# A change to a kernel

A Trainium2 kernel in raw Bass. Each change is traced through the code before it is run; then its result is given, and at the end why.

## The inputs

From the reference program:

~~~python
kernel_name = 'mk_gps_d1_gnn_r32_f3b2b7'
~~~

The reference program's inputs, by name, type and shape:

~~~text
x: float32 [3125, 256]
src: int32 [50000]
dst: int32 [50000]
edge_attr_64: float32 [50000, 64]
L0_gnn_W_fc: float32 [256, 256]
L0_gnn_W_e: float32 [64, 256]
L0_gnn_attn_h: float32 [8, 32]
L0_gnn_attn_e: float32 [8, 32]
L0_gnn_attn_t: float32 [8, 32]
L0_gnn_bias: float32 [8, 32]
L0_mix_Wqkv: float32 [768, 256]
L0_mix_bqkv: float32 [768]
L0_mix_Wproj: float32 [256, 256]
L0_mix_bproj: float32 [256]
L0_mix_temperature: float32 [1, 8, 1, 1]
L0_ffn_W_gat: float32 [256, 16]
L0_ffn_att_src: float32 [4, 4]
L0_ffn_att_dst: float32 [4, 4]
L0_ffn_b_gat: float32 [16]
L0_ffn_ln_gamma: float32 [16]
L0_ffn_ln_beta: float32 [16]
L0_ffn_W1: float32 [4, 256, 512]
L0_ffn_b1: float32 [4, 512]
L0_ffn_W2: float32 [4, 512, 256]
L0_ffn_b2: float32 [4, 256]
L0_ffn_edge_index: int32 [2, 32768]
~~~

## The kernel

This version passes the check below. Parts that the changes do not touch are left out, as marked.

~~~python
from contextlib import ExitStack
import concourse.bass as bass
from concourse import mybir
F32 = mybir.dt.float32
BF16 = mybir.dt.bfloat16
I32 = mybir.dt.int32
ALU = mybir.AluOpType
ACT = mybir.ActivationFunctionType
AX_X = mybir.AxisListType.X
RMAX = bass.bass_isa.ReduceOp.max
P = 128
N = 3125
T = (N + P - 1) // P
NT = T * P
C = 256
CB = C // P
H, D = 8, 32
HALF = H // CB
E = 50000
K4 = 4
GE = K4 * P
G1 = (E + GE - 1) // GE
# ... lines 23 to 32 left out
SC = float(D) ** 0.25
# ... lines 34 to 65 left out
def prepare(nc, io, keep, edge, dram):
    with ExitStack() as ctx:
# ... lines 68 to 82 left out
        vare, rstd, half = sb("vare", [P, T]), sb("rstd", [P, T]), sb("half", [P, T])
# ... lines 84 to 87 left out
        dsti, dstf, dstb = sb("dsti", [P, G1, K4], I32), sb("dstf", [P, G1, K4]), sb("dstb", [P, G1, K4])
        red, redall = sb("red", [P, H2X]), sb("redall", [P, H2X])
        rbase, rball = sb("rbase", [P, G1]), sb("rball", [P, G1])
        basef = sb("basef", [P, G1])
        ee = sb("ee", [P, T * PAIRS * 2, H])
        dri, drf, drb = sb("dri", [G1, GE], I32), sb("drf", [G1, GE]), sb("drb", [G1, GE])
        rowbase, relrow = sb("rowbase", [G1, 1]), sb("relrow", [G1, GE], BF16)
# ... lines 95 to 158 left out
        def _(pool):
# ... lines 160 to 171 left out
            for h in range(HALF):
# ... lines 173 to 180 left out
            for h in range(HALF):
# ... lines 182 to 199 left out
        def _(v):
# ... lines 201 to 203 left out
            for n, vec in enumerate((ah, at)):
                step(v.tensor_tensor(prod[:], wf[:, :, 0:C], vec[:].unsqueeze(1).broadcast_to([P, CB, C]), ALU.mult))
                step(v.tensor_reduce(wf[:, :, C + n * H:C + n * H + H],
                                     prod[:].rearrange("p c (h d) -> p c h d", h=H), AX_X, ALU.add))
            step(v.tensor_tensor(prod[:, 0, :], we[:], ae[:], ALU.mult))
            step(v.tensor_reduce(wee[:], prod[:, 0, :].rearrange("p (h d) -> p h d", h=H), AX_X, ALU.add))
# ... lines 210 to 219 left out
            v.tensor_scalar(vare[:], mv[:, :, 1], EPS_LN, None, ALU.add).then_inc(var_made, 1)
            step(v.tensor_copy(dstf[:], dsti[:]))
            step(v.tensor_scalar(dstb[:], dstf[:], 0.0, FAR, ALU.is_lt, ALU.mult))
            step(v.tensor_tensor(dstb[:], dstb[:], dstf[:], ALU.add))
# ... lines 224 to 227 left out
            step(v.tensor_tensor(drb[:], drb[:], drf[:], ALU.add))
# ... lines 229 to 250 left out
            step(v.tensor_tensor(edge.rel[:], dstf[:], basef[:].unsqueeze(2).broadcast_to([P, G1, K4]), ALU.subtract))
# ... lines 252 to 259 left out
            step(v.tensor_tensor(bound[:], redall[:, 0:H], redall[:, H:H2X], ALU.add))
            v.tensor_tensor(arg[:, :, 0, :], ehet[:, :, 0:H], wide(redall[:, 0:H]), ALU.subtract).then_inc(args_made, 1)
            step(v.tensor_tensor(arg[:, :, 1, :], et, wide(bound[:]), ALU.add))
# ... lines 263 to 306 left out
        def _(act):
# ... lines 308 to 334 left out
            act.activation(edge.e12[:, :, 0:H], ee[:, 0:G1 * K4, :], ACT.Exp).then_inc(e_ready, 1)
            act.activation(edge.e12[:, :, H:H2X], ee[:, 0:G1 * K4, :], ACT.Exp, scale=0.2).then_inc(e_ready, 1)
def attend(nc, io, keep, edge, dram):
    with ExitStack() as ctx:
# ... lines 339 to 344 left out
        idx = sb("idx", [P, G1 * K4], I32)
# ... lines 346 to 357 left out
        sq = sb("sq", [P, C])
        ss = [sb(f"ss{b}", [P, H]) for b in range(3)]
        rn = [sb(f"rn{b}", [P, H]) for b in range(3)]
        mhalf, rq = sb("mhalf", [P, H]), sb("rq", [P, H])
        both = sb("both", [P, 3 * C + H * TAIL])
        vt = [both[:, b * C:(b + 1) * C] for b in range(3)]
        tail = both[:, 3 * C:3 * C + H * TAIL].rearrange("p (h d) -> p h d", h=H)
        rec = both[:, 0:2 * C].rearrange("p (c n) -> p c n", c=CB)
        rem = rec
        mixT = both[:, 2 * C:4 * C].rearrange("p (c n) -> p c n", c=CB)
        phi = sb("phi", [P, 16 * H * D])
        kv = sb("kv", [P, CB, 4, P])
        kv16, kvlin, gram = sb("kv16", [P, CB, P]), sb("kvlin", [P, CB, P]), sb("gram", [P, CB, P])
        ksum, vsum = sb("ksum", [P, CB]), sb("vsum", [P, CB])
        farw, s1, s2 = sb("farw", [P, CB, 16]), sb("s1", [P, D]), sb("s2", [P, D])
        qn = sb("qn", [P, C])
        parts = [sb(f"part{n}", [P, CB, 2 * P], BF16) for n in range(3)]
        stack = [sb(f"stack{b}", [3 * D, H, 2 * P], BF16) for b in range(2)]
        qTs = [wqkv[:, :, C:2 * C], wqkv[:, :, 2 * C:3 * C]]
        psE, psP, psG = psum("psE"), psum("psP"), psum("psG")
        psS = [psum(f"psS{b}") for b in range(2)]
        acc = [psum("psKA"), psum("psKB")]
        accT = psum("psKC")
        psQ, psN = acc, accT
        dup = psG[:, 0:H * DUP].rearrange("p (h d) -> p h d", h=H)
        weight = psG[:, H * DUP:H * DUP + K4 * H].rearrange("p (k h) -> p k h", k=K4)
        feat = phi[:].rearrange("p (d h i) -> p h d i", d=16, h=H)
        ring = phi[:].rearrange("p (s j n) -> p s j n", s=8, j=2)
        diag = phi[:, 3584:3584 + P]
        kvt = phi[:, 0:1024].rearrange("p (c f) -> p c f", c=CB)
        twice = phi[:, 1024:1024 + 960].rearrange("p (d i) -> p d i", d=15)
        skew = bass.AP(phi[:].tensor, 1024 + 31, [[16 * H * D, P], [1, D], [63, 15]])
        loaded, filled, b_made, v_step, p_step = (sem("loaded"), sem("filled"), sem("b_made"), sem("v_step"),
                                                  sem("p_step"))
        idx_loaded = sem("idx_loaded")
        rel_loaded = [sem(f"rel_loaded{b}") for b in range(3)]
        etw_loaded = [sem(f"etw_loaded{b}") for b in range(3)]
        got_rows = [sem(f"got_rows{b}") for b in range(3)]
        ohT_made, et_found, et_taken = sem("ohT_made"), sem("et_found"), sem("et_taken")
        msg_made, scattered, added = sem("msg_made"), sem("scattered"), sem("added")
        projected, squared, ss_made, rn_made, rn_used = (sem("projected"), sem("squared"), sem("ss_made"),
                                                         sem("rn_made"), sem("rn_used"))
        phi_made, k_summed = sem("phi_made"), sem("k_summed")
        kv_laid, kv_turned, kv_copied = sem("kv_laid"), sem("kv_turned"), sem("kv_copied")
        qn_made, q_turned, q_copied, split_step, split_made, stacked = (
            sem("qn_made"), sem("q_turned"), sem("q_copied"), sem("split_step"), sem("split_made_q"), sem("stacked"))
        paired, pair_squared, valued = sem("paired"), sem("pair_squared"), sem("valued")
        gram_done, wq_made, norm_summed, mix_made, out_summed, x_added = (
            sem("gram_done"), sem("wq_made"), sem("norm_summed"), sem("mix_made"), sem("out_summed"), sem("x_added"))
# ... lines 407 to 412 stand in the diff
            return P * min(2, T - 2 * b)
        def tiles(b):
            return range(2 * b, min(T, 2 * b + 2))
        STACKS = 16 * 3 * HALF
        def head_of(r):
            return r // 8 * HALF + r % HALF, r % 8 // HALF * 2
        def chunk_of(i):
            return i // STEPS * 5 + i % STEPS // 4
        def slots_at(step):
            return range(step * QG // (NB * STEPS), (step + 1) * QG // (NB * STEPS))
        def slot_of(step):
            return KG + 1 + step * QG // (NB * STEPS)
        @block.sync
        def _(sp):
            sp.dma_start(idx[:], io["src"]).then_inc(idx_loaded, 16)
            def load(g):
                if g >= 3:
                    sp.wait_ge(ohT_made, g - 2)
                sp.dma_start(rel[g % 3][:], dram.rel[g:g + 1, :].broadcast_to([P, GE])).then_inc(rel_loaded[g % 3], 16)
                if g >= 3:
# ... lines 433 to 438 stand in the diff
            sp.dma_start(phi[:, 0:3 * C], io["bqkv"].broadcast_to([P, 3 * C])).then_inc(loaded, 16)
# ... lines 440 to 446 stand in the diff
            pool.wait_ge(p_step, 1)
            pool.wait_ge(idx_loaded, 16)
            def gather(g):
                if g >= 3:
                    pool.wait_ge(msg_made, g - 2)
                for k in range(K4):
                    col = g * K4 + k
                    pool.indirect_dma_start(out=got[g % 3][:, k, :], out_offset=None, in_=dram.table,
                                            in_offset=bass.IndirectOffsetOnAxis(ap=idx[:, col:col + 1], axis=0)
                                            ).then_inc(got_rows[g % 3], 16)
            def inverse_norm(n):
                pool.wait_ge(ss_made, n + 1)
                if n >= 3:
                    pool.wait_ge(rn_used, n - 2)
                pool.tensor_tensor(rn[n % 3][:], ss[n % 3][:], mhalf[:], ALU.pow).then_inc(rn_made, 1)
            norms_after = {0: [0], 1: [1], KG - 1: [T], KG + 1: [T + 1], KG + 3: [T + 2, T + 3]}
# ... lines 463 to 469 stand in the diff
                    inverse_norm(n)
        @block.vector
        def _(v):
            count = [0]
            def step(ins):
                ins.then_inc(v_step, 1)
                count[0] += 1
                return count[0]
            def need(n):
                v.wait_ge(v_step, n)
            def seq(ins):
                need(step(ins))
            def turn(g):
                v.wait_ge(rel_loaded[g % 3], 16 * (g // 3 + 1))
                if g >= 2:
                    v.wait_ge(et_found, g - 1)
                v.tensor_scalar(ohT[g % 2][:], rel[g % 3][:], keep.lane[:], None, ALU.is_equal).then_inc(ohT_made, 1)
            def one_hot(g):
                if g >= 2:
                    v.wait_ge(scattered, g - 1)
                step(v.tensor_tensor(oh[g % 2][:], keep.iota[:].unsqueeze(1).broadcast_to([P, K4, WN]),
                                     edge.rel[:, g, :].unsqueeze(2).broadcast_to([P, K4, WN]), ALU.is_equal))
            def edges(g):
                gb = got[g % 3]
                v.wait_ge(got_rows[g % 3], 16 * K4 * (g // 3 + 1))
                step(v.tensor_tensor(fac[:], gb[:, :, C:TF], edge.e12[:, g * K4:g * K4 + K4, :], ALU.mult))
                v.wait_ge(et_found, g + 1)
                v.tensor_reduce(tb[:], psE[:, 0:K4 * 3 * H2X].rearrange("p (k a r) -> p k r a", k=K4, a=3), AX_X, ALU.add
                                ).then_inc(et_taken, 1)
                if g + 2 < G1:
                    turn(g + 2)
                need(count[0])
                v.wait_ge(et_taken, g + 1)
                s = step(v.tensor_tensor(fac[:], fac[:], tb[:], ALU.mult))
                need(s)
                if g >= 2:
                    v.wait_ge(scattered, g - 1)
                s = step(v.tensor_tensor(msg[g % 2][:, :, C:C + H], fac[:, :, 0:H], fac[:, :, H:H2X], ALU.max))
                by = msg[g % 2][:, :, C:C + H]
                if g < KG:
                    by = weight
                    s = step(v.tensor_tensor(by, fac[:, :, 0:H], fac[:, :, H:H2X], ALU.max))
                need(s)
                v.tensor_tensor(msg[g % 2][:, :, 0:C].rearrange("p k (h d) -> p k h d", d=D),
                                gb[:, :, 0:C].rearrange("p k (h d) -> p k h d", d=D),
                                by.unsqueeze(3).broadcast_to([P, K4, H, D]),
                                ALU.mult).then_inc(msg_made, 1)
                if g >= 1:
                    add_window(g - 1)
                if g + 1 < G1:
                    one_hot(g + 1)
            def add_window(g):
# ... lines 522 to 526 left out
                v.tensor_tensor(to, to, psS[g % 2][:, 0:3 * WN].rearrange("p (c n) -> p c n", c=3), ALU.add
                                ).then_inc(added, 1)
            def sum_squares(n):
                floor = EPS_N ** 2 if n < T else (EPS_N / SC) ** 2
                v.wait_ge(squared, n + 1)
                if n >= 3:
                    v.wait_ge(rn_made, n - 2)
                seq(v.tensor_reduce(ss[n % 3][:], sq[:].rearrange("p (h d) -> p h d", h=H), AX_X, ALU.add))
                v.tensor_scalar(ss[n % 3][:], ss[n % 3][:], floor, None, ALU.max).then_inc(ss_made, 1)
            def features(t):
# ... lines 537 to 547 left out
                window = bass.AP(psG[:].tensor, 0, [[512, P], [DUP, H], [1, 16], [1, D]])
# ... lines 549 to 574 left out
            v.tensor_scalar(temp[:], temp[:], SC, None, ALU.mult).then_inc(b_made, 1)
            sum_squares(0)
            sum_squares(1)
            for t in range(T):
# ... lines 579 to 581 left out
                sum_squares(t + 2)
            v.wait_ge(k_summed, T)
            step(v.memset(diag[:], 0.0))
            def lay(half):
                step(v.tensor_scalar(farw[:, half, :], accT[:, half * TAIL:half * TAIL + 16], 0.5 * SC ** 2, None,
                                     ALU.mult))
                seq(v.tensor_scalar(kvt[:, half, :], acc[half][:], 0.5 * SC ** 2, None, ALU.mult))
# ... lines 589 to 591 left out
                seq(v.tensor_reduce(s1[:], kvt[:, half, D:512].rearrange("p (d i) -> p i d", i=D), AX_X, ALU.add))
                seq(v.tensor_reduce(s2[:], skew, AX_X, ALU.add))
                seq(v.tensor_tensor(s1[:], s1[:], s2[:], ALU.add))
                seq(v.tensor_tensor(s1[:].rearrange("p (a i) -> p a i", a=2), s1[:].rearrange("p (a i) -> p a i", a=2),
                                    farw[:, half, :].unsqueeze(1).broadcast_to([P, 2, 16]), ALU.add))
                v.tensor_tensor(kvt[:, half, 0:D], kvt[:, half, 0:D], s1[:], ALU.subtract).then_inc(kv_laid, 1)
            def copy_back(n, to, col):
                v.wait_ge(kv_turned, n + 1)
                v.tensor_copy(to, psG[:, col * P:col * P + P]).then_inc(kv_copied, 1)
# ... lines 601 to 606 left out
            edges(KG)
# ... lines 608 to 611 left out
            for half in range(CB):
                at = CB * TAIL + half * (D + 1)
                for h in range(HALF):
                    step(v.tensor_scalar(gram[D * h:D * h + D, half, D * h:D * h + D], accT[D * h:D * h + D, at:at + D],
                                         0.5 * SC ** 2 / N, None, ALU.mult))
                step(v.tensor_scalar(ksum[:, half:half + 1], accT[:, at + D:at + D + 1], SC ** 3 / N, None, ALU.mult))
                step(v.tensor_scalar(vsum[:, half:half + 1], accT[:, (half + 1) * TAIL - 1:(half + 1) * TAIL], SC ** 4,
                                     None, ALU.mult))
                for h in range(HALF):
                    hh = HALF * half + h
                    last = v.tensor_copy(diag[D * h:D * h + D, 16 * hh:16 * hh + 16], farw[D * h:D * h + D, half, :])
                last.then_inc(kv_laid, 1)
                copy_back(8 + 2 * half, kv16[:, half, :], 0)
                seq(v.memset(diag[:], 0.0))
                for h in range(HALF):
                    last = v.tensor_scalar(diag[D * h:D * h + D, D * h:D * h + D],
                                           accT[D * h:D * h + D, half * TAIL + 16:half * TAIL + 16 + D],
                                           SC ** 3, None, ALU.mult)
                last.then_inc(kv_laid, 1)
                copy_back(9 + 2 * half, kvlin[:, half, :], 1)
                seq(v.memset(diag[:], 0.0))
            def scaled(t):
                n = T + t
                v.wait_ge(rn_made, n + 1)
                if t >= 1:
                    v.wait_ge(qn_made, t)
                v.tensor_tensor(rq[:], rn[n % 3][:], temp[:], ALU.mult).then_inc(rn_used, 1)
                v.wait_ge(rn_used, n + 1)
                if t >= 1:
                    v.wait_ge(q_turned, t)
                v.tensor_tensor(qn[:].rearrange("p (h d) -> p h d", h=H), raw[n % 3][:].rearrange("p (h d) -> p h d", h=H),
                                rq[:].unsqueeze(2).broadcast_to([P, H, D]), ALU.mult).then_inc(qn_made, 1)
            def split(b):
                w = width(b)
                whole = qTs[b % 2][:, :, 0:w]
                v.wait_ge(q_copied, 2 * b + len(tiles(b)))
                if b >= 1:
                    v.wait_ge(stacked, STACKS * b)
                if b >= 2:
                    v.wait_ge(mix_made, b - 1)
                v.tensor_copy(parts[0][:, :, 0:w], whole).then_inc(split_step, 1)
                v.wait_ge(split_step, 3 * b + 1)
                v.tensor_tensor(rem[:, :, 0:w], whole, parts[0][:, :, 0:w], ALU.subtract).then_inc(split_step, 1)
                v.wait_ge(split_step, 3 * b + 2)
                v.tensor_copy(parts[1][:, :, 0:w], rem[:, :, 0:w]).then_inc(split_step, 1)
                v.wait_ge(split_step, 3 * b + 3)
                v.tensor_tensor(parts[2][:, :, 0:w], rem[:, :, 0:w], parts[1][:, :, 0:w], ALU.subtract
                                ).then_inc(split_made, 1)
            def weigh(b):
                w = width(b)
                v.wait_ge(gram_done, b + 1)
                v.wait_ge(split_made, min(NB, b + 2))
                if b >= 1:
                    v.wait_ge(mix_made, b)
                for half in range(CB):
# ... lines 667 to 678 stand in the diff
                if b >= 1:
                    v.wait_ge(out_summed, b)
                need(inverted[b])
                for half in range(CB):
                    last = v.scalar_tensor_tensor(mixT[:, half, 0:w], psN[:, half * 2 * P:half * 2 * P + w],
                                                  vsum[:, half:half + 1], rec[:, half, 0:w], ALU.add, ALU.mult)
                last.then_inc(mix_made, 1)
            def add_mix(b):
                n = len(tiles(b))
                v.wait_ge(out_summed, b + 1)
                to = keep.x[:, 2 * b:2 * b + n, :]
                v.tensor_tensor(to, to, psG[:, 0:n * C].rearrange("p (t c) -> p t c", t=n), ALU.add).then_inc(x_added, 1)
            inverted = {}
            scaled(0)
            scaled(1)
            sum_squares(T + 2)
# ... lines 695 to 722 stand in the diff
            def square(n):
                act.wait_ge(projected, n + 1)
                if 3 <= n < T + 3:
                    act.wait_ge(rn_used, n - 2)
                if n >= T + 3:
                    act.wait_ge(qn_made, n - T - 2)
                act.copy(raw[n % 3][:], psP[:, 0:C])
                if n < T:
                    if n >= 3:
                        act.wait_ge(k_summed, n - 2)
                    act.mul(vt[n % 3], psP[:, C:2 * C], 1.0 / N)
                if n >= 1:
                    act.wait_ge(ss_made, n)
                act.activation(sq[:], psP[:, 0:C], ACT.Square).then_inc(squared, 1)
            def turned(t):
                b, i = t // 2, t % 2
                act.wait_ge(q_turned, t + 1)
                if b >= 2 and i == 0:
                    act.wait_ge(valued, (b - 2) * 5 + 1)
                    act.wait_ge(wq_made, b - 1)
# ... lines 743 to 757 stand in the diff
                if i >= 8:
                    act.wait_ge(valued, chunk_of(i - 8) + 1)
                pair = psQ[i % 2][:].rearrange("p (j n) -> p j n", j=2)
                n = 2 if r < STEPS - 1 else 1
                act.activation(ring[:, i % 8, 0:n, 0:w], pair[:, 0:n, 0:w], ACT.Square).then_inc(pair_squared, 1)
            for n in range(T + 2):
                square(n)
            turned(0)
# ... lines 766 to 783 stand in the diff
                pe.wait_ge(ohT_made, g + 1)
                pe.wait_ge(etw_loaded[g % 3], 16 * (g // 3 + 1))
                if g >= 1:
                    pe.wait_ge(et_taken, g)
                for k in range(K4):
                    last = pe.matmul(psE[:, k * 3 * H2X:(k + 1) * 3 * H2X], ohT[g % 2][:, k * P:k * P + P], etw[g % 3][:],
                                     start=True, stop=True)
                last.then_inc(et_found, 1)
            def scatter(g):
                pe.wait_ge(msg_made, g + 1)
                if g >= 2:
                    pe.wait_ge(added, g - 1)
                to = psS[g % 2]
                for c in range(CB):
                    for k in range(K4):
                        pe.matmul(to[:, c * WN:c * WN + WN], msg[g % 2][:, k, c * P:c * P + P], oh[g % 2][:, k, :],
                                  start=(k == 0), stop=(k == K4 - 1))
                for k in range(K4):
                    last = pe.matmul(to[32 * k:32 * k + 32, CB * WN:CB * WN + WN], msg[g % 2][:, k, C:MSG],
                                     oh[g % 2][:, k, :], start=True, stop=True)
                last.then_inc(scattered, 1)
            def project(n):
                t = n % T
                lo, hi = (C, 3 * C) if n < T else (0, C)
                if n >= 1:
                    pe.wait_ge(squared, n)
                for c in range(CB):
                    pe.matmul(psP[:, 0:hi - lo], keep.xT[:, c, t * P:t * P + P], wqkv[:, c, lo:hi], start=(c == 0),
                              stop=False)
                pe.matmul(psP[:, 0:hi - lo], selm[:] if t == T - 1 else sel3[:], b3[:, lo:hi], start=False, stop=True
                          ).then_inc(projected, 1)
            def sum_keys(t):
                last_tile = t == T - 1
                pe.wait_ge(phi_made, t + 1)
                for half in range(CB):
                    for h in range(HALF):
                        hh = HALF * half + h
                        rows = slice(D * h, D * h + D)
                        pe.matmul(acc[half][rows, :], vt[t % 3][:, hh * D:hh * D + D],
                                  phi[:].rearrange("p (d h i) -> p h d i", d=16, h=H)[:, hh, :, :],
                                  start=False, stop=last_tile, skip_group_check=True)
                    for h in range(HALF):
                        hh = HALF * half + h
                        rows = slice(D * h, D * h + D)
                        pe.matmul(accT[rows, half * TAIL:(half + 1) * TAIL], vt[t % 3][:, hh * D:hh * D + D],
                                  tail[:, hh, :], start=False, stop=last_tile, skip_group_check=True)
                    for h in range(HALF):
                        hh = HALF * half + h
                        rows = slice(D * h, D * h + D)
                        at = CB * TAIL + half * (D + 1)
# ... lines 834 to 836 left out
            def turn_back(n, block_in, col):
                if n >= 1:
                    pe.wait_ge(kv_copied, n)
                pe.transpose(psG[:, col * P:col * P + P], block_in, keep.ident[:]).then_inc(kv_turned, 1)
            def turn_q(t):
                pe.wait_ge(qn_made, t + 1)
                pe.wait_ge(squared, min(2 * T, T + 2 * (t // 2) + 2))
                if t >= 1:
                    pe.wait_ge(q_copied, t)
                for c in range(CB):
                    last = pe.transpose(psP[:, c * P:c * P + P], qn[:, c * P:c * P + P], keep.ident[:])
                last.then_inc(q_turned, 1)
            def pair(b, r):
                i, w, p = b * STEPS + r, width(b), b % 2
                if r == 0:
                    pe.wait_ge(stacked, STACKS * (b + 1))
# ... lines 853 to 855 left out
                if r < STEPS - 1:
                    h, d0 = head_of(r)
                    for j in range(2):
                        last = pe.matmul(to[:, j * 2 * P:j * 2 * P + w], edge.pairs[0:3 * D, (d0 + j) * P:(d0 + j + 1) * P],
                                         stack[p][:, h, 0:w], start=True, stop=True)
                else:
                    for h in range(H):
                        last = pe.matmul(to[:, 0:w], edge.far[0:3 * D, FAR0 - 16 * h:FAR0 - 16 * h + P], stack[p][:, h, 0:w],
                                         start=(h == 0), stop=(h == H - 1))
                last.then_inc(paired, 1)
            def values(b, q):
                w, p = width(b), b % 2
# ... lines 868 to 874 left out
                if q < 4:
                    i = b * STEPS + 4 * q
                    half, d0 = q // 2, q % 2 * 2
                    pe.wait_ge(pair_squared, i + 4)
                    for j in range(2):
                        for hl in range(HALF):
# ... lines 881 to 883 left out
                else:
                    i = b * STEPS + STEPS - 1
# ... lines 886 to 890 left out
            def grams(b):
                w = width(b)
                if b >= 1:
                    pe.wait_ge(x_added, b)
                for half in range(CB):
                    last = pe.matmul(psG[:, half * 2 * P:half * 2 * P + w], gram[:, half, :], qTs[b % 2][:, half, 0:w],
                                     start=True, stop=True)
                last.then_inc(gram_done, 1)
            def norms(b):
                w = width(b)
                pe.wait_ge(wq_made, b + 1)
                for half in range(CB):
                    last = pe.matmul(psG[:, half * 2 * P:half * 2 * P + w], keep.ones[:], rec[:, half, 0:w],
                                     start=True, stop=True)
                last.then_inc(norm_summed, 1)
            def out(b):
                pe.wait_ge(mix_made, b + 1)
                for i in range(len(tiles(b))):
                    for half in range(CB):
                        last = pe.matmul(psG[:, i * C:i * C + C], mixT[:, half, i * P:i * P + P], wproj[:, half, :],
                                         start=(half == 0), stop=(half == CB - 1))
                last.then_inc(out_summed, 1)
            find(0)
            pe.wait_ge(b_made, 1)
            for bank in (acc[0], acc[1], accT):
                for c in range(2):
                    pe.matmul(bank[:, c * 2 * P:(c + 1) * 2 * P], gram[:, 0, :], gram[:].rearrange("p c n -> p (c n)"),
                              start=True, stop=False, skip_group_check=True)
            project(0)
            project(1)
            for t in range(T):
                find(2 * t + 1)
                scatter(2 * t)
                project(t + 2)
                sum_keys(t)
                find(2 * t + 2)
                scatter(2 * t + 1)
            pe.wait_ge(kv_laid, 1)
            for dg in range(4):
                turn_back(dg, kvt[:, 0, dg * P:dg * P + P], dg % 2)
            pe.wait_ge(kv_laid, 2)
            for dg in range(4):
                turn_back(4 + dg, kvt[:, 1, dg * P:dg * P + P], dg % 2)
            find(KG + 1)
            scatter(KG)
            for half in range(CB):
                for j in range(2):
                    pe.wait_ge(kv_laid, CB + 2 * half + j + 1)
                    turn_back(8 + 2 * half + j, diag[:], j)
            turn_q(0)
            turn_q(1)
            pe.wait_ge(q_copied, 2)
            project(T + 2)
# ... lines 944 to 974 stand in the diff
            return ctx.enter_context(nc.sbuf_tensor(name, shape, dt))
        def psum(name):
            return ctx.enter_context(nc.psum_tensor(name, [P, 512], F32))
        def sem(name):
            return ctx.enter_context(nc.semaphore(name))
        sums = [sb(f"sums{b}", [P, CB, P]) for b in range(2)]
        dens = [sb(f"dens{b}", [P, P]) for b in range(2)]
        rden = sb("rden", [P, H])
        part = sb("part", [P, C])
        bias, bias2 = sb("bias", [P, C]), sb("bias2", [P, C])
        stats, agg = sb("stats_c", [P, 6]), sb("agg_c", [P, 2])
        mv = sb("mv_c", [P, T, 2])
        vare, rstd, half = sb("vare_c", [P, T]), sb("rstd_c", [P, T]), sb("half_c", [P, T])
        xn = [sb(f"xn_c{b}", [P, C]) for b in range(2)]
        xt = [sb(f"xt_c{b}", [P, CB, P]) for b in range(2)]
        wg = sb("wg", [P, CB, HC + 2 * H2])
        as_, ad = sb("as_", [P, HC]), sb("ad", [P, HC])
        prod = sb("prod_c", [P, CB, HC])
        amax = sb("amax", [P, H2])
        er, lor_i, lor = sb("er", [G2, GE], I32), sb("lor_i", [G2, GE], I32), sb("lor", [G2, GE], BF16)
        psG = [psum(f"psG{b}") for b in range(2)]
        psX = [psum(f"psXc{b}") for b in range(2)]
        psH = [psum(f"psH{b}") for b in range(2)]
        loaded, v_step, p_step = sem("loaded_c"), sem("v_step_c"), sem("p_step_c")
        staged, turned, joined = sem("staged"), sem("turned"), sem("joined")
        var_made, rstd_made = sem("var_made_c"), sem("rstd_made_c")
        xn_made, xn_turned, xt_copied, h_summed, h_copied = (sem("xn_made_c"), sem("xn_turned_c"), sem("xt_copied_c"),
                                                             sem("h_summed"), sem("h_copied"))
        weights_made, amax_made, stored, amax_all = (sem("weights_made_c"), sem("amax_made"), sem("stored_c"),
                                                     sem("amax_all"))
        edges_loaded, lo_made = sem("edges_loaded"), sem("lo_made")
        block = ctx.enter_context(nc.Block())
        @block.sync
        def _(sp):
            sp.dma_start(bias[:], io["bias"].broadcast_to([P, C])).then_inc(loaded, 16)
            sp.dma_start(bias2[:], io["bproj"].broadcast_to([P, C])).then_inc(loaded, 16)
            sp.dma_start(wg[:, :, 0:HC], io["W_gat"].rearrange("(c p) n -> p c n", p=P)).then_inc(loaded, 16)
            sp.dma_start(as_[:], io["att_src"].broadcast_to([P, HC])).then_inc(loaded, 16)
            sp.dma_start(ad[:], io["att_dst"].broadcast_to([P, HC])).then_inc(loaded, 16)
            sp.dma_start(er[:], io["dst2"]).then_inc(edges_loaded, 16)
            sp.wait_ge(lo_made, 1)
            sp.dma_start(dram.lorow, lor[:]).then_inc(stored, 16)
            sp.wait_ge(stored, 16)
        @block.gpsimd
        def _(pool):
            step = Chain(pool, p_step)
            step(pool.memset(half[:], -0.5))
            pool.wait_ge(var_made, 1)
            pool.tensor_tensor(rstd[:], vare[:], half[:], ALU.pow).then_inc(rstd_made, 1)
# ... lines 1024 to 1026 left out
        def _(act):
            def stage(t, b, first):
                if not first:
                    wait(act, turned, t - 1)
# ... lines 1031 to 1055 left out
        def _(v):
            step = Chain(v, v_step)
            v.wait_ge(loaded, 80)
            step(v.tensor_tensor(bias[:], bias[:], bias2[:], ALU.add))
            for n, vec in enumerate((as_, ad)):
                step(v.tensor_tensor(prod[:], wg[:, :, 0:HC], vec[:].unsqueeze(1).broadcast_to([P, CB, HC]), ALU.mult))
                v.tensor_reduce(wg[:, :, HC + n * H2:HC + n * H2 + H2],
                                prod[:].rearrange("p c (h x) -> p c h x", h=H2), AX_X, ALU.add
# ... lines 1064 to 1068 left out
            def join(t, b):
                wait(v, turned, t + 1)
                xr = keep.x[:, bass.ds(t, 1), :].rearrange("p a c -> p (a c)")
                step(v.tensor_scalar(rden[:], psG[b][:, C:C + H], TINY, None, ALU.max))
                step(v.reciprocal(rden[:], rden[:]))
                step(v.tensor_tensor(part[:].rearrange("p (h d) -> p h d", h=H),
                                     psG[b][:, 0:C].rearrange("p (h d) -> p h d", h=H),
                                     rden[:].unsqueeze(2).broadcast_to([P, H, D]), ALU.mult))
                step(v.tensor_tensor(part[:], part[:], bias[:], ALU.add))
                step(v.tensor_tensor(xr, xr, part[:], ALU.add))
# ... lines 1079 to 1088 left out
            v.tensor_scalar(vare[:], mv[:, :, 1], EPS_LN, None, ALU.add).then_inc(var_made, 1)
# ... lines 1090 to 1107 left out
        def _(pe):
            def turn(t, b, first):
# ... lines 1110 to 1112 left out
                for c in range(CB):
                    pe.transpose(psG[b][:, c * P:c * P + P], sums[b][:, c, :], keep.ident[:])
                pe.matmul(psG[b][:, C:C + H], dens[b][:], keep.sel8[:], start=True, stop=True).then_inc(turned, 1)
# ... lines 1116 to 1142 left out
def finish(nc, io, keep, dram):
    with ExitStack() as ctx:
# ... lines 1145 to 1174 left out
        mean, var, rstd, half = sb("mean", [P, T]), sb("var", [P, T]), sb("rstd_e", [P, T]), sb("half_e", [P, T])
# ... lines 1176 to 1198 left out
        for u in range(len(units) + 1):
            n_down = blocks[units[u - 1][0]][1] if u else 0
            for j in range(4):
                if u < len(units):
                    pieces.append(("up", u, j))
                if j < n_down:
                    pieces.append(("down", u - 1, j))
                    downs.append((u - 1, j))
# ... lines 1207 to 1292 left out
        def _(v):
            count = [0]
            def step(ins):
                ins.then_inc(v_step, 1)
                count[0] += 1
                return count[0]
            def need(n):
                v.wait_ge(v_step, n)
            def seq(ins):
                need(step(ins))
# ... lines 1303 to 1306 left out
            seq(v.tensor_tensor(arg[:, 2], hd[:, :, R2:R2 + H2], am, ALU.add))
# ... lines 1308 to 1348 left out
            def keep_y(p):
# ... lines 1350 to 1353 left out
                v.tensor_tensor(ystore[:, tile_of(u, i), x, :], ps2[n % 3][:, 0:C], b2[:, x, :], ALU.add
                                ).then_inc(y_made, 1)
            def edges(g, made, after):
# ... lines 1357 to 1366 left out
                s = step(v.tensor_reduce(tb[:], tm[:], AX_X, ALU.add))
# ... lines 1368 to 1397 left out
            step(v.tensor_tensor(num[:], agg[:, :, 0:HC], own[:], ALU.add))
            seq(v.tensor_tensor(den[:], agg[:, :, HC:R2], exs[:], ALU.add))
            seq(v.tensor_scalar(den[:], den[:], 1e-16, None, ALU.add))
            s = step(v.reciprocal(den[:], den[:]))
# ... lines 1402 to 1406 left out
            seq(v.tensor_tensor(num[:], num[:], bg[:].unsqueeze(1).broadcast_to([P, T, HC]), ALU.add))
            s = step(v.tensor_reduce(mean[:], num[:], AX_X, ALU.add))
# ... lines 1409 to 1416 left out
            seq(v.tensor_reduce(var[:], sq, AX_X, ALU.add))
            v.tensor_scalar(var[:], var[:], 1.0 / HC, EPS_LN, ALU.mult, ALU.add).then_inc(var_made, 1)
# ... lines 1419 to 1423 left out
            s = step(v.tensor_tensor(num[:], num[:], bet[:].unsqueeze(1).broadcast_to([P, T, HC]), ALU.add))
            breathe()
            need(s)
            seq(v.tensor_reduce(sc[:], num[:].rearrange("p t (h x) -> p t x h", x=X), AX_X, ALU.add))
# ... lines 1428 to 1441 left out
            seq(v.tensor_reduce(rank[:], beat[:], AX_X, ALU.add))
# ... lines 1443 to 1446 left out
            seq(v.tensor_reduce(total[:], gate[:], AX_X, ALU.add))
            seq(v.reciprocal(total[:], total[:]))
# ... lines 1449 to 1451 left out
            def add_bias(t):
                xr = keep.x[:, t, :]
                for x in range(X):
                    seq(v.scalar_tensor_tensor(xr, b2[:, x, :], gate[:, t, x:x + 1], xr, ALU.mult, ALU.add))
            def add_kept(t):
                xr = keep.x[:, t, :]
                for x in range(X):
                    ins = v.scalar_tensor_tensor(xr, ystore[:, t, x, :], gate[:, t, x:x + 1], xr, ALU.mult, ALU.add)
# ... lines 1460 to 1463 left out
            for n, p in enumerate(gated):
# ... lines 1465 to 1472 left out
                v.scalar_tensor_tensor(xr, ps2[d % 3][:, 0:C], gate[:, t, x:x + 1], xr, ALU.mult, ALU.add
# ... lines 1474 to 1550 left out
class Edge:
    def __init__(self, nc, ctx):
# ... lines 1553 to 1556 left out
        self.e12 = sb("e12", [P, G1 * K4, H2X])
        self.base = sb("base", [P, G1], I32)
        self.rel = sb("rel", [P, G1, K4], BF16)
        self.acc = sb("acc", [P, CB + 1, NW])
class Scratch:
    def __init__(self, nc):
        self.table = nc.dram_tensor("source_table", [NT, TF], F32).ap()
        self.et = nc.dram_tensor("target_scores", [NW, 3 * H2X], BF16).ap()
        self.rel = nc.dram_tensor("relative_rows", [G1, GE], BF16).ap()
# ... lines 1566 to 1577 left out
def kernel(**inputs):
# ... lines 1579 to 1585 left out
    src = pad(a["src"], G1 * GE).reshape(G1 * K4, P).T
    dstrow = pad(a["dst"], G1 * GE, -1).reshape(G1, GE)
    dst = dstrow.reshape(G1, K4, P).transpose(2, 0, 1)
# ... lines 1589 to 1616 left out
~~~

## The check

Each version is built for the chip and then run in the instruction-level simulator with its race detector on. The run must end, and the outputs must be finite and agree with the reference within bounds. A version can fail by a data race, a semaphore race, a deadlock, NaN or inf, wrong values, a read of memory that it has not written, or a refusal by the build. The simulator fills memory that was never written with NaN and refuses most reads of bytes that still belong to an earlier tile.

## Change 1, to the kernel above

~~~diff
--- before.py
+++ after.py
@@ -407,6 +407,8 @@
         block = ctx.enter_context(nc.Block())
         NB = (T + 1) // 2
         STEPS = 17
+        LAG = 2
+        SPLIT_AT = 9
         KG = 2 * T
         QG = G1 - KG - 1
         def width(b):
@@ -433,6 +435,18 @@
                     sp.wait_ge(et_found, g - 2)
                 base = sp.value_load(edge.base[0:1, g:g + 1], min_val=0, max_val=NT - 1)
                 sp.dma_start(etw[g % 3][:], dram.et[bass.ds(base, WN), :]).then_inc(etw_loaded[g % 3], 16)
+            def restack(b):
+                w = width(b)
+                sp.wait_ge(split_made, b + 1)
+                if b >= 2:
+                    sp.wait_ge(paired, (b - 1) * STEPS)
+                for n in range(3):
+                    for h in range(HALF):
+                        sp.dma_start(stack[b % 2][D * n:D * n + D, h::HALF, 0:w], parts[n][D * h:D * h + D, :, 0:w]
+                                     ).then_inc(stacked, 16)
+            restack_before = {min(G1, KG + 6): [0]}
+            for b in range(NB - 1):
+                restack_before.setdefault(min(G1, slot_of(b * STEPS + SPLIT_AT + 1) + 3), []).append(b + 1)
             load(0)
             load(1)
             sp.dma_start(wqkv[:], io["WqkvT"].rearrange("(c p) n -> p c n", p=P)).then_inc(loaded, 16)
@@ -440,7 +454,11 @@
             sp.dma_start(wproj[:], io["WprojT"].rearrange("(c p) n -> p c n", p=P)).then_inc(loaded, 16)
             sp.dma_start(temp[:], io["temp"].broadcast_to([P, H])).then_inc(loaded, 16)
             for g in range(2, G1):
+                for b in restack_before.get(g, ()):
+                    restack(b)
                 load(g)
+            for b in restack_before.get(G1, ()):
+                restack(b)
         @block.gpsimd
         def _(pool):
             pool.memset(mhalf[:], -0.5).then_inc(p_step, 1)
@@ -463,7 +481,7 @@
             for n in range(2, T):
                 norms_after.setdefault(2 * n - 1, []).append(n)
             for b in range(NB - 2):
-                norms_after.setdefault(slot_of(b * STEPS + 14) + 1, []).extend(T + t for t in tiles(b + 2))
+                norms_after.setdefault(slot_of(b * STEPS + 12) + 1, []).extend(T + t for t in tiles(b + 2))
             for g in range(G1):
                 gather(g)
                 for n in norms_after.get(g, ()):
@@ -667,12 +685,11 @@
                     last = v.scalar_tensor_tensor(rec[:, half, 0:w], psG[:, half * 2 * P:half * 2 * P + w],
                                                   ksum[:, half:half + 1], qTs[b % 2][:, half, 0:w], ALU.add, ALU.mult)
                 last.then_inc(wq_made, 1)
-            def invert(b):
+            def invert(b, half):
                 w = width(b)
                 v.wait_ge(norm_summed, b + 1)
-                seq(v.tensor_scalar(rec[:, :, 0:w], psG[:].rearrange("p (c n) -> p c n", c=CB)[:, :, 0:w], SC ** 4, None,
-                                    ALU.add))
-                step(v.reciprocal(rec[:, :, 0:w], rec[:, :, 0:w]))
+                seq(v.tensor_scalar(rec[:, half, 0:w], psG[:, half * 2 * P:half * 2 * P + w], SC ** 4, None, ALU.add))
+                step(v.reciprocal(rec[:, half, 0:w], rec[:, half, 0:w]))
             def quotient(b):
                 w = width(b)
                 v.wait_ge(valued, (b + 1) * 5)
@@ -695,28 +712,28 @@
             sum_squares(T + 3)
             split(0)
             for b in range(NB + 1):
-                for r in range(STEPS if b < NB else 5):
+                for r in range(STEPS if b < NB else 7):
                     if b < NB:
                         for g in slots_at(b * STEPS + r):
                             edges(KG + 1 + g)
                     if r == 3 and b >= 1:
                         quotient(b - 1)
-                    if r == 4 and b >= 1:
+                    if r == 6 and b >= 1:
                         add_mix(b - 1)
                     if b == NB:
                         continue
                     if b + 1 < NB:
-                        if r in (5, 7) and 2 * b + 2 + (r - 5) // 2 < T:
-                            scaled(2 * b + 2 + (r - 5) // 2)
-                        if r == 11:
+                        if r in (3, 5) and 2 * b + 2 + (r - 3) // 2 < T:
+                            scaled(2 * b + 2 + (r - 3) // 2)
+                        if r == SPLIT_AT:
                             split(b + 1)
-                    if r == 12:
+                    if r == 11:
                         weigh(b)
-                    if r == 14:
-                        invert(b)
+                    if r in (14, 15):
+                        invert(b, r - 14)
                         inverted[b] = count[0]
-                    if r in (13, 15) and 2 * b + 4 + (r - 13) // 2 < T:
-                        sum_squares(T + 2 * b + 4 + (r - 13) // 2)
+                    if r in (10, 12) and 2 * b + 4 + (r - 10) // 2 < T:
+                        sum_squares(T + 2 * b + 4 + (r - 10) // 2)
             add_window(G1 - 1)
         @block.scalar
         def _(act):
@@ -743,15 +760,6 @@
                     act.wait_ge(split_made, b - 1)
                 act.copy(qTs[b % 2][:, :, i * P:i * P + P], psP[:, 0:C].rearrange("p (c n) -> p c n", c=CB)
                          ).then_inc(q_copied, 1)
-            def restack(b):
-                w = width(b)
-                act.wait_ge(split_made, b + 1)
-                if b >= 2:
-                    act.wait_ge(paired, (b - 1) * STEPS)
-                for n in range(3):
-                    for h in range(HALF):
-                        act.dma_start(stack[b % 2][D * n:D * n + D, h::HALF, 0:w], parts[n][D * h:D * h + D, :, 0:w]
-                                      ).then_inc(stacked, 16)
             def square_pair(b, r):
                 i, w = b * STEPS + r, width(b)
                 act.wait_ge(paired, i + 1)
@@ -766,18 +774,15 @@
             turned(1)
             square(T + 2)
             square(T + 3)
-            restack(0)
             act.wait_ge(kv_copied, 12)
             for b in range(NB):
                 for r in range(STEPS):
                     square_pair(b, r)
                     if b + 1 < NB:
-                        if r in (7, 9) and 2 * b + 2 + (r - 7) // 2 < T:
-                            turned(2 * b + 2 + (r - 7) // 2)
-                        if r == 13:
-                            restack(b + 1)
-                    if r in (12, 14) and 2 * b + 4 + (r - 12) // 2 < T:
-                        square(T + 2 * b + 4 + (r - 12) // 2)
+                        if r in (5, 7) and 2 * b + 2 + (r - 5) // 2 < T:
+                            turned(2 * b + 2 + (r - 5) // 2)
+                    if r in (9, 11) and 2 * b + 4 + (r - 9) // 2 < T:
+                        square(T + 2 * b + 4 + (r - 9) // 2)
         @block.tensor
         def _(pe):
             def find(g):
@@ -944,31 +949,32 @@
             project(T + 3)
             pe.wait_ge(kv_copied, 12)
             for b in range(NB + 1):
-                for r in range(STEPS if b < NB else 5):
+                for r in range(STEPS if b < NB else 6):
                     i = b * STEPS + r
-                    if b < NB:
-                        for g in slots_at(i):
+                    for g in slots_at(i - LAG) if i >= LAG else ():
+                        if g < QG:
                             if KG + 2 + g < G1:
                                 find(KG + 2 + g)
                             scatter(KG + 1 + g)
+                    if b < NB:
                         pair(b, r)
                     if b < NB and r in (5, 9, 13):
                         values(b, (r - 5) // 4)
                     if b >= 1 and r in (1, 2):
                         values(b - 1, 2 + r)
-                    if r == 3 and b >= 1:
+                    if r == 5 and b >= 1:
                         out(b - 1)
                     if b == NB:
                         continue
-                    if r == 11:
+                    if r == 10:
                         grams(b)
                     if r == 13:
                         norms(b)
-                    if b + 1 < NB and r in (7, 9) and 2 * b + 2 + (r - 7) // 2 < T:
-                        turn_q(2 * b + 2 + (r - 7) // 2)
-                    if r in (12, 14) and 2 * b + 4 + (r - 12) // 2 < T:
+                    if b + 1 < NB and r in (5, 7) and 2 * b + 2 + (r - 5) // 2 < T:
+                        turn_q(2 * b + 2 + (r - 5) // 2)
+                    if r in (9, 11) and 2 * b + 4 + (r - 9) // 2 < T:
                         pe.wait_ge(q_copied, 2 * b + 4)
-                        project(T + 2 * b + 4 + (r - 12) // 2)
+                        project(T + 2 * b + 4 + (r - 9) // 2)
 def combine(nc, io, keep, edge, dram):
     with ExitStack() as ctx:
         def sb(name, shape, dt=F32):
~~~

### Trace

1. The diff, in order.
   - Constants: `LAG = 2` and `SPLIT_AT = 9` are added.
   - Sync: `restack(b)` arrives. It waits on `split_made` and `paired`, copies `parts` to `stack[b % 2]` and increments `stacked`. The table `restack_before` places it before chosen `load(g)` calls, or after the last one.
   - Pool: `norms_after` uses offset 12 instead of 14 (`ss`, `rn`, `rn_made`).
   - Vector: `invert` works per half on `rec` and `psG`. `add_mix` moves to r = 6, `scaled` to 3 and 5, `split` to 9, `weigh` to 11, `invert` to 14 and 15, `sum_squares` to 10 and 12. The tail runs 7 steps.
   - Scalar: `restack` leaves. `turned` moves to 5 and 7, `square` to 9 and 11.
   - PE: `find` and `scatter` lag two steps. `out` moves to 5, `grams` to 10, `turn_q` to 5 and 7, `project` to 9 and 11. The tail runs 6 steps.

2. Constants. T = 25, so NB = 13 and KG = 50. G1 = ceil(50000/512) = 98 and QG = 47. NB * STEPS = 221 and STACKS = 16 * 3 * 4 = 192. `slots_at(s)` is `range(s*47//221, (s+1)*47//221)`. Steps 0 to 3 give nothing (4*47 = 188), and step 4 gives [0] (235//221 = 1). Slot 3 falls at step 18 and slot 46 at step 220.

3. Placement of `restack`. The first key is min(98, 56) = 56, holding [0]. For b = 0 in the loop, `slot_of(10) + 3` = 51 + 2 + 3 = 56, so 1 is appended to the same key. For b = 1, step 27 gives 51 + 5 + 3 = 59 for block 2. For b = 11, step 197 gives 51 + 41 + 3 = 95 for block 12. All thirteen blocks are restacked once, in rising order.

4. Can `restack(1)` before `load(56)` starve the vector engine of the rows it needs to reach `split(1)`? `turn(56)` is called in `edges(54)`, which is slot 3 at step 18. `split(1)` runs at step 9, ahead of it. Block 2 is similar: `load(59)` is needed by `edges(57)`, slot 6 at step 32, while `split(2)` runs at step 26. That direction is sound.

5. Can sync reach `restack(0)` at all before PE needs it? Sync is one program, so `load(2)` to `load(55)` stand ahead of it. Each load with g >= 3 holds `sp.wait_ge(ohT_made, g - 2)` and `sp.wait_ge(et_found, g - 2)`.
   - `load(54)` wants `ohT_made` >= 52 and `et_found` >= 52.
   - `load(55)` wants `ohT_made` >= 53 and `et_found` >= 53.

   `ohT_made` reaches 53 with `turn(52)`, called in `edges(50)`, that is `edges(KG)`, before the pair loop. That half is met.

6. `et_found` rises by one per `find`, through `last.then_inc(et_found, 1)`. Before its pair loop PE calls `find(0)`, then `find(2t+1)` and `find(2t+2)` for t = 0..24, which is 1 to 50, then `find(KG + 1)` = `find(51)`. These are 52 calls, so the value is 52. `load(54)` passes and `load(55)` needs one more, `find(52)`.

7. Where is `find(52)`? It is `find(KG + 2 + g)` with g = 0, under `for g in slots_at(i - LAG)`. With LAG = 2, i = 2..5 look at steps 0..3 and get nothing. At i = 6, `slots_at(4)` = [0], so `find(52)` is issued there. In PE's program `pair(0, 0)` to `pair(0, 5)` come first.

8. `pair(0, 0)` opens with `pe.wait_ge(stacked, STACKS * (b + 1))`, that is 192. The only printed increments of `stacked` are the DMAs of `restack`, on sync, and the first are the twelve of `restack(0)`, 12 * 16 = 192, after `load(55)`. The chain closes:
   - PE waits at `pair(0, 0)` for `restack(0)`.
   - Sync waits in `load(55)` for `et_found` >= 53.
   - That is `find(52)`, behind `pair(0, 0)` on PE.

   Matmuls run in program order and a blocked wait stops the engine's own later instructions, so `find(52)` cannot pass it.

9. Could the lag be the cause instead? With LAG = 0, `find(52)` would stand at i = 4, still behind `pair(0, 0)`. The cause is the key KG + 6. Before the change, `restack(0)` was on the scalar queue, which had no dependence on `et_found` >= 53 there, so the same PE order finished. No increment of `et_found` outside `find` is printed.

10. The other engines then stop too. Scalar waits in `square_pair(0, 0)` for `paired` >= 1. Vector runs `split(0)` and reaches `edges(52)` (slot 1, step 9), where `v.wait_ge(et_found, g + 1)` wants 53. Even `edges(51)` at step 4 is short of nothing on that count (52 is enough). Neither engine can release PE.

11. Remaining places, briefly.
   - `stack[b % 2]` reuse: `paired` >= (b-1)*17 covers all pairs of block b-2, and `split(b)` waits for `stacked` before rewriting `parts`.
   - `invert(b, half)`: `norm_summed` covers both halves of `psG` and PE's reads of `rec`. The last `inverted[b] = count[0]` is after half 1, so `quotient` waits for both.
   - `rec` is `rem`: `split(b+1)` at r = 9 follows `quotient(b-1)` at r = 3 and precedes `weigh(b)` at r = 11, which waits on `split_made` b+2.
   - `psG`: `out(b-1)` at r = 5, `add_mix` at r = 6 and `grams(b)` at r = 10 with `x_added` >= b keep order.
   - PE tail: for i = 221 and 222, `slots_at` gives steps 219 and 220, so slot 46 is scattered.
   - `psP`: `turn_q(2)` at r = 5 waits `squared` >= 29, reached by squares 0..28. `project(29)` at r = 9 waits `q_copied` >= 4, from `turned(3)` at r = 7.

12. Weighing. Steps 5 to 8 give a three-link cycle, met at the first pair on every schedule, with each count fixed by printed lines. Nothing examined in step 11 fails, and those places mostly lie after the stop. The forecast is a hang, with sync in `load(55)` and PE at `pair(0, 0)`.

Verdict before the run: it deadlocks (chance of passing: 3 in 100).

### Result

The version deadlocked.

~~~text
DeadlockException: Deadlock detected!
simulate(): machine quiescent with 55 timeline(s) still parked — deadlock:
  core 0 I-11272: parked on SemWait { wait: SyncWait { sync_type: semaphore, id: 168, ant_name: Some("stacked"), wait_mode: sem_ge_imm, wait_value: Some(192), wait_reg: None }, receive_overhead_ns: 29 }
  core 0 I-11292: par
~~~

## Trying a fix

Step 8 found it: the parked wait for `stacked` at 192 matches PE's `pair(0, 0)`; the message is cut after that. A repair must put `restack(0)` between `load(52)`, which `edges(KG)` needs before `split(0)`, and `load(55)`. `KG + 4` leaves a load of margin each way.

~~~diff
--- before.py
+++ after.py
@@ -445,5 +445,5 @@
                         sp.dma_start(stack[b % 2][D * n:D * n + D, h::HALF, 0:w], parts[n][D * h:D * h + D, :, 0:w]
                                      ).then_inc(stacked, 16)
-            restack_before = {min(G1, KG + 6): [0]}
+            restack_before = {min(G1, KG + 4): [0]}
             for b in range(NB - 1):
                 restack_before.setdefault(min(G1, slot_of(b * STEPS + SPLIT_AT + 1) + 3), []).append(b + 1)
~~~

`load(53)` needs `et_found` >= 51, and PE supplies 52 before its pair loop. `load(53)` is first needed by `turn(53)` and `load(54)` by `turn(54)`, both after `split(0)`. `restack(1)` stays before `load(56)`: `load(55)` gets its 53 from `find(52)` at step 6, long before `pair(1, 0)`. Later keys have similar room. The risk is a second fault in the many moved steps or in left-out waits, hidden until now by the early stop. Chance of passing: 86 in 100.

The patched version passed the check.

The pass confirms that `KG + 4` cures the deadlock, with `LAG` and the move to sync kept; nothing was run on a chip. With the patch, `load(54)` and `load(55)` stand behind the wait on `split_made`. The try's "A repair must put `restack(0)` between" is too strong: issuing `find(52)` ahead of `pair(0, 0)`, or leaving block 0 on the scalar queue, would also break the cycle.

## Why change 1 failed

The rule comes from the code: each engine takes its waits in program order, so DMAs placed late in a queue inherit every wait ahead of them. Before the change `restack(0)` sat on the scalar queue, behind no `et_found` wait. A chip would hang too, since no printed increment outside the cycle can bring `et_found` to 53 or `stacked` to 192 (not run).

The trace in hindsight. Steps 5 to 8 decided it and hold, with step 3 fixing the key at 56. Step 10 is false in one detail: the vector engine does not reach `edges(52)` at step 9. It stops by r = 5, in `scaled(3)`, where `v.wait_ge(q_turned, t)` wants 3. Only `turn_q(0)` and `turn_q(1)` stand before PE's pair loop, and `turn_q(2)` stands behind `pair(0, 0)`. Its conclusion, that neither engine can release PE, still holds. The patched version's pass supports step 9, since it leaves `LAG` alone, and the closures of step 11 in the simulator.

To carry over. When a block of DMAs moves to another engine's queue, list every wait that now stands ahead of it in that program, and count whether each is met by increments that do not themselves stand behind a wait on the block.
